# A change to a kernel

A Trainium2 kernel in raw Bass for eight cores. Each change is traced through the code before it is run; then its result is given, and at the end why.

## The inputs

From the reference program:

~~~python
kernel_name = 'mk_decoder_postln_d2_seqx_r8_d0ede3'
~~~

The reference program's inputs, by name, type and shape, before any split over the cores:

~~~text
x: float32 [16, 64, 512]
ctx_4096: float32 [16, 64, 512]
L0_attn_weight_qkv: float32 [6144, 512]
L0_attn_weight_proj: float32 [512, 4096]
L0_xattn_Wq: float32 [512, 512]
L0_xattn_bq: float32 [512]
L0_xattn_Wk: float32 [512, 512]
L0_xattn_bk: float32 [512]
L0_xattn_Wv: float32 [512, 512]
L0_xattn_bv: float32 [512]
L0_xattn_interference: float32 [16, 4, 4]
L0_xattn_amp: float32 [1]
L0_xattn_Wo: float32 [512, 512]
L0_xattn_bo: float32 [512]
L0_ffn_W_base: float32 [512, 512]
L0_ffn_b_base: float32 [512]
L0_ffn_W_router: float32 [8, 512]
L0_ffn_b_router: float32 [8]
L0_ffn_lora_A: float32 [8, 512, 16]
L0_ffn_lora_B: float32 [8, 16, 512]
L1_attn_Wq: float32 [4096, 512]
L1_attn_Wk: float32 [1024, 512]
L1_attn_Wv: float32 [1024, 512]
L1_attn_Wo: float32 [512, 4096]
L1_xattn_Wq: float32 [512, 512]
L1_xattn_bq: float32 [512]
L1_xattn_Wk: float32 [512, 128]
L1_xattn_bk: float32 [128]
L1_xattn_Wv: float32 [512, 128]
L1_xattn_bv: float32 [128]
L1_xattn_Wo: float32 [512, 512]
L1_xattn_bo: float32 [512]
L1_ffn_router_w: float32 [512, 16]
L1_ffn_router_b: float32 [16]
L1_ffn_router_bias: float32 [16]
L1_ffn_ew1: float32 [16, 512, 128]
L1_ffn_eb1: float32 [16, 128]
L1_ffn_ew2: float32 [16, 512, 128]
L1_ffn_eb2: float32 [16, 128]
L1_ffn_ew3: float32 [16, 128, 512]
L1_ffn_eb3: float32 [16, 512]
L1_ffn_sw1: float32 [512, 256]
L1_ffn_sb1: float32 [256]
L1_ffn_sw2: float32 [512, 256]
L1_ffn_sb2: float32 [256]
L1_ffn_sw3: float32 [256, 512]
L1_ffn_sb3: float32 [512]
~~~

## The kernel

This version passes the check below. Parts that the changes do not touch are left out, as marked.

~~~python
from contextlib import ExitStack
import numpy as np
import concourse.bass as bass
from concourse import mybir
F32 = mybir.dt.float32
F32R = mybir.dt.float32r
ALU = mybir.AluOpType
ACT = mybir.ActivationFunctionType
AX = mybir.AxisListType
CORES = 8
P = 128
SEQ_A, SEQ_B, DM = 16, 64, 512
BATCHES = SEQ_A // CORES
KC = DM // P
# ... lines 15 to 25 left out
BLOCK = 1024
# ... lines 27 to 30 left out
def wait(engine, semaphore, value):
    if value > 0:
        engine.wait_ge(semaphore, value)
def three_pass(pe, out, s_hi, s_lo, m_hi, m_lo, start, stop):
    pe.matmul(out, s_hi, m_hi, start=start, stop=False, skip_group_check=True)
    pe.matmul(out, s_hi, m_lo, start=False, stop=False, skip_group_check=True)
    return pe.matmul(out, s_lo, m_hi, start=False, stop=stop, skip_group_check=True)
# ... lines 38 to 41 left out
class WeightStream:
    def __init__(self, nc, ctx, flat):
        self.nc, self.flat = nc, flat
        self.raw = ctx.enter_context(nc.sbuf_tensor("w_raw", [P, RAW_SLOTS, BLOCK], F32))
        self.w_hi = ctx.enter_context(nc.sbuf_tensor("w_hi", [P, SPLIT_SLOTS, BLOCK], F32R))
        self.w_lo = ctx.enter_context(nc.sbuf_tensor("w_lo", [P, SPLIT_SLOTS, BLOCK], F32R))
# ... lines 48 to 50 left out
        self.widths, self.used_by, self.offset, self.split_at, self.split = [], [], [0], {}, []
        self.n_load = 0
    def block(self, width, used_by, split=False):
        n = len(self.widths)
        self.widths.append(width)
        self.used_by.append(used_by)
        self.offset.append(self.offset[-1] + P * width)
        if split:
            self.split_at[n] = len(self.split)
            self.split.append(n)
        return n
# ... lines 62 to 70 left out
    def arrived(self, engine, n):
        engine.wait_ge(self.loaded[n % RAW_SLOTS], 16 * (n // RAW_SLOTS + 1))
    def high(self, act, n):
        m, w = self.split_at[n], self.widths[n]
        self.arrived(act, n)
        if m >= SPLIT_SLOTS:
            act.wait_ge(*self.used_by[self.split[m - SPLIT_SLOTS]])
        self.nc.scalar.copy(self.w_hi[:, m % SPLIT_SLOTS, 0:w], self.raw[:, n % RAW_SLOTS, 0:w]).then_inc(self.hi_done, 1)
    def low(self, dve, n):
        m, w = self.split_at[n], self.widths[n]
        dve.wait_ge(self.hi_done, m + 1)
        dve.tensor_tensor(self.w_lo[:, m % SPLIT_SLOTS, 0:w], self.raw[:, n % RAW_SLOTS, 0:w],
                          self.w_hi[:, m % SPLIT_SLOTS, 0:w].bitcast(F32), ALU.subtract).then_inc(self.lo_done, 1)
    def ready(self, pe, n):
        if n in self.split_at:
            pe.wait_ge(self.lo_done, self.split_at[n] + 1)
        else:
            self.arrived(pe, n)
    def halves(self, n, start, stop):
        s = self.split_at[n] % SPLIT_SLOTS
        return self.w_hi[:, s, start:stop], self.w_lo[:, s, start:stop]
    def columns(self, n, start, stop):
        return self.raw[:, n % RAW_SLOTS, start:stop]
class Core:
    def __init__(self, nc, ctx, d):
        self.nc, self.d = nc, d
        sb = lambda name, shape, dt=F32: ctx.enter_context(nc.sbuf_tensor(name, shape, dt))
        self.stream = WeightStream(nc, ctx, d["weights"])
        self.x = sb("x", [P, DM])
        self.xT = sb("xT", [P, KC, P])
        self.ident = sb("ident", [P, P])
        self.ctx_raw = sb("ctx_raw", [P, KC, P])
        self.bank = ctx.enter_context(nc.psum_tensor("banks", [P, 8, 512], F32))
        self.sem = lambda name: nc.alloc_semaphore(name=name)
        self.norm_semaphores = [self.sem("norm_" + name) for name in Norm.NAMES]
        self.cross_semaphores = [self.sem("cross_" + name) for name in CrossAttention.NAMES]
        self.still = sb("still", [P, P])
        self.still_set = self.sem("still_set")
        self.eps = sb("eps", [P, 1])
        self.eps_set = self.sem("eps_set")
        self.ident_loaded = self.sem("ident_loaded")
        self.ctx_loaded = self.sem("ctx_loaded")
    def project(self, pe, out, blocks, n, start=True, stop=True, source=None, chunks=range(KC)):
        x = self.xT if source is None else source
        per_block = KC // len(blocks)
        for k in chunks:
            if k % per_block == 0:
                self.stream.ready(pe, blocks[k // per_block])
            col = k % per_block * n
            mm = pe.matmul(out, x[:, k, :], self.stream.columns(blocks[k // per_block], col, col + n),
                           start=start and k == 0, stop=stop and k == KC - 1, skip_group_check=True)
        return mm
    def busy(self, pe, b, n):
        for _ in range(n):
            pe.matmul(self.bank[:, b, 0:P], self.still[:], self.still[:], start=True, stop=True, skip_group_check=True)
    def residual(self, pe, out, start):
        return pe.matmul(out, self.ident[:], self.x[:], start=start, stop=False, skip_group_check=True)
class Norm:
    CHAIN = 6
    HALF = DM // 2
    NAMES = ("step", "dev_done", "normed", "turned", "x_front_done", "x_back_done")
    def __init__(self, core, ctx, name, i, out_bank, turn_banks, out_done):
        self.core, self.nc, self.i = core, core.nc, i
        sb = lambda n, shape: ctx.enter_context(core.nc.sbuf_tensor(f"{name}_{n}", shape, F32))
        self.stats, self.mv = sb("stats", [P, 6]), sb("mv", [P, 2])
        self.neg_half, self.dev, self.rstd, self.newton, self.unused = [sb(n, [P, 1]) for n in ("neg_half", "dev", "rstd", "newton", "unused")]
        self.step, self.dev_done, self.normed, self.turned, self.x_front_done, self.x_back_done = core.norm_semaphores
# ... lines 138 to 140 left out
    def rows(self, dve):
# ... lines 142 to 157 left out
        for h in range(2):
            half = slice(h * self.HALF, (h + 1) * self.HALF)
            nc.vector.tensor_scalar(x[:, half], self.out[:, half], self.mv[:, 0:1], self.rstd[:, 0:1],
                                    ALU.subtract, ALU.mult).then_inc(self.normed, 1)
    def root(self, act, after=None):
# ... lines 163 to 166 left out
    def halves(self, xT, h):
        return xT[:, h * KC // 2:(h + 1) * KC // 2, :].rearrange("p k n -> p (k n)")
# ... lines 169 to 175 left out
    def front(self, act):
        act.wait_ge(self.turned, 2 * self.i + 1)
        self.nc.scalar.copy(self.halves(self.core.xT, 0), self.turn_banks[0]).then_inc(self.x_front_done, 1)
    def back(self, dve):
        dve.wait_ge(self.turned, 2 * self.i + 2)
        self.nc.vector.tensor_copy(self.halves(self.core.xT, 1), self.turn_banks[1]).then_inc(self.x_back_done, 1)
# ... lines 182 to 187 stand in the diff
        self.rows = rows
        self.tensors = {n: ctx.enter_context(core.nc.sbuf_tensor(f"{name}_{n}", [rows.get(n, P), w], F32)) for n, w in widths.items()}
        self.semaphore = core.sem(f"{name}_small_loaded")
        self.loaded = (self.semaphore, 16 * len(widths))
# ... lines 192 to 199 left out
class ColumnAttention:
    def __init__(self, core, ctx):
        self.core, self.nc = core, core.nc
        sb = lambda name, shape, dt=F32, where=ctx: where.enter_context(core.nc.sbuf_tensor(f"l0a_{name}", shape, dt))
        sem = lambda name: core.sem(f"l0a_{name}")
# ... lines 205 to 219 left out
        (self.xq_loaded, self.mask_loaded, self.keys_loaded, self.x_loaded, self.q_done, self.qT_hi_done, self.qT_lo_done, self.absorbed,
         self.qk_even_done, self.qk_odd_done, self.scores_done, self.masked, self.scores_turned, self.top_done, self.shifted, self.exp_done,
         self.total_done, self.inv_done, self.prob_ready, self.zeroed, self.prob_turned, self.pbd_front_done, self.pbd_back_done,
         self.u_front_done, self.u_back_done, self.o_done, self.o_hi_done, self.o_lo_done, self.out_done) = map(sem, names)
        self.averaged = {b: sem(f"averaged{b}") for b in (4, 5, 6, 7)}
        block = core.stream.block
        self.wq, self.wk = {}, {}
        for g in range(GROUPS):
            if g == 0:
                self.wq[g] = [block(DM, (self.q_done, 1)) for _ in range(KC)]
                continue
            first = block(BLOCK, (self.q_done, g + 1))
            if g % 2 == 1:
                self.wk[g // 2] = block(BLOCK, (self.absorbed, KC * (g + 1)), split=True)
            self.wq[g] = [first, block(BLOCK, (self.q_done, g + 1))]
        self.rows = [block(BLOCK, (self.averaged[5], 2 * (i + 1))) for i in range(JS // 2)]
        self.wv, self.wo = [], {}
        for g in range(GROUPS):
            if g % 2 == 0:
                self.wv.append(block(BLOCK, (self.o_done, g + 2)))
            if g > 0:
                self.wo[g - 1] = [block(BLOCK, (self.out_done, 2 * g - 1 + h), split=True) for h in range(2)]
        self.wo[GROUPS - 1] = [block(BLOCK, (self.out_done, 2 * GROUPS - 1 + h), split=True) for h in range(2)]
        self.last = (self.out_done, 2 * GROUPS)
    def sync(self, sp):
        core, d = self.core, self.core.d
        sp.dma_start(core.xT[:].rearrange("p k n -> p (k n)"), d["xqT"]).then_inc(self.xq_loaded, 16)
# ... lines 247 to 256 left out
    def tensor(self, pe):
        core, bank, stream = self.core, self.core.bank, self.core.stream
        def query(g):
            wait(pe, self.qT_lo_done, g - 1)
            per_block = KC // len(self.wq[g])
            for k in range(KC):
                n = self.wq[g][k // per_block]
                if k % per_block == 0:
                    stream.ready(pe, n)
                for h in range(QPG):
                    col = k % per_block * DM + h * HD
                    mm = pe.matmul(bank[:, g % 2, h * P:(h + 1) * P], stream.columns(n, col, col + HD), core.xT[:, k, :],
                                   start=k == 0 and h == 0, stop=k == KC - 1, skip_group_check=True)
            mm.then_inc(self.q_done, 1)
        def absorb(g):
            pe.wait_ge(self.qT_lo_done, g + 1)
            stream.ready(pe, self.wk[g // 2])
            for c in range(KC):
                wait(pe, (self.qk_even_done, self.qk_odd_done)[c % 2], 2 * (g - 1) + c // 2 + 1)
                col = g % 2 * DM + c * P
                w_hi, w_lo = stream.halves(self.wk[g // 2], col, col + P)
                three_pass(pe, bank[:, 4 + c, :], w_hi, w_lo, self.qT_hi[:, g % 2], self.qT_lo[:, g % 2], True, True).then_inc(self.absorbed, 1)
        def scores(q, j):
            wait(pe, self.masked, q - 1)
            for i in range(4):
                pair = QUARTER_PAIRS * q + 4 * j + i
                for c in range(KC):
                    mm = pe.matmul(bank[i * PAIR_KEYS:(i + 1) * PAIR_KEYS, q % 2, j * P:(j + 1) * P],
                                   self.xkT[:, c, pair * PAIR_KEYS:(pair + 1) * PAIR_KEYS],
                                   self.qk[:, c, 4 * pair:4 * pair + 4, :].rearrange("p t h -> p (t h)"),
                                   start=c == 0, stop=c == KC - 1, skip_group_check=True, tile_position=(0, i * PAIR_KEYS))
            if j == 1:
                mm.then_inc(self.scores_done, 1)
        def turn_scores(q):
# ... lines 291 to 293 left out
            wait(pe, self.shifted, q - 1)
# ... lines 295 to 303 left out
        def average(j):
            if j % 2 == 0:
                pe.wait_ge(self.pbd_front_done, j // 2 + 1)
                pe.wait_ge(self.pbd_back_done, j // 2 + 1)
                stream.ready(pe, self.rows[j // 2])
            for c in (2, 3, 0, 1):
                for r in range(2):
                    b, rows = 4 + 2 * (c // 2) + r, slice(64 * r, 64 * (r + 1))
                    if c % 2 == 0:
                        wait(pe, self.u_back_done if c == 2 else self.u_front_done, 2 * (j - 1) + r + 1)
                    col = j % 2 * DM + c * P
                    mm = pe.matmul(bank[:, b, c % 2 * 2 * P:(c % 2 + 1) * 2 * P], stream.columns(self.rows[j // 2], col, col + P)[rows],
                                   self.pbd[rows, j].rearrange("p i n -> p (i n)"), start=True, stop=True,
                                   skip_group_check=True, tile_position=(64 * r, 0))
                    if c % 2 == 1:
                        mm.then_inc(self.averaged[b], 1)
        def values(g):
            wait(pe, self.o_lo_done, g - 1)
            if g % 2 == 0:
                stream.ready(pe, self.wv[g // 2])
            for n, k in enumerate((2, 3, 0, 1)):
# ... lines 325 to 327 left out
                mm = pe.matmul(bank[:, g % 2, :], stream.columns(self.wv[g // 2], col, col + P),
                               self.u[:, k, QPG * g:QPG * (g + 1), :].rearrange("p h n -> p (h n)"),
                               start=n == 0, stop=n == KC - 1, skip_group_check=True)
            mm.then_inc(self.o_done, 1)
        def output(g):
            pe.wait_ge(self.o_lo_done, g + 1)
            for h in range(QPG):
                if h % 2 == 0:
                    stream.ready(pe, self.wo[g][h // 2])
                w_hi, w_lo = stream.halves(self.wo[g][h // 2], h % 2 * DM, (h % 2 + 1) * DM)
                mm = three_pass(pe, bank[:, 2, :], self.oT_hi[:, g % 2, h, :], self.oT_lo[:, g % 2, h, :], w_hi, w_lo,
# ... lines 339 to 390 left out
    def scalar(self, act):
        nc, bank, stream = self.nc, self.core.bank, self.core.stream
        def read_absorbed(g):
            for c in (1, 3):
                act.wait_ge(self.absorbed, KC * g + c + 1)
                nc.scalar.copy(*self.absorbed_keys(g, c)).then_inc(self.qk_odd_done, 1)
        for g in range(GROUPS):
            act.wait_ge(self.q_done, g + 1)
            wait(act, self.absorbed, KC * (g - 1))
            nc.scalar.copy(self.qT_hi[:, g % 2], bank[:, g % 2, :]).then_inc(self.qT_hi_done, 1)
# ... lines 401 to 408 left out
        def read_probs(q):
            act.wait_ge(self.prob_turned, q + 1)
            nc.scalar.copy(*self.diagonal(q, 0))
            nc.scalar.copy(*self.diagonal(q, 1)).then_inc(self.pbd_front_done, 1)
        def read_averages(j):
            for r in range(2):
                act.wait_ge(self.averaged[4 + r], j + 1)
                nc.scalar.copy(*self.averages(j, 0, r)).then_inc(self.u_front_done, 1)
# ... lines 417 to 429 left out
        for g in range(GROUPS):
            act.wait_ge(self.o_done, g + 1)
            wait(act, self.out_done, 2 * (g - 1))
            nc.scalar.copy(*self.by_row(self.oT_hi, g)).then_inc(self.o_hi_done, 1)
            for n in self.next_outputs(g):
                stream.high(act, n)
    def vector_queries(self, dve):
        nc, bank, stream = self.nc, self.core.bank, self.core.stream
# ... lines 438 to 442 left out
        for g in range(GROUPS):
            dve.wait_ge(self.qT_hi_done, g + 1)
            nc.vector.tensor_tensor(self.qT_lo[:, g % 2], bank[:, g % 2, :], self.qT_hi[:, g % 2].bitcast(F32),
                                    ALU.subtract).then_inc(self.qT_lo_done, 1)
# ... lines 447 to 451 left out
    def vector_softmax(self, dve):
        nc, bank = self.nc, self.core.bank
        def mask_scores(q):
            dve.wait_ge(self.scores_done, q + 1)
            wait(dve, self.scores_turned, q - 1)
            nc.vector.tensor_tensor(self.sT[:, q % 2], bank[:, q % 2, 0:2 * P].rearrange("p (j n) -> p j n", j=2),
                                    bcast(self.mask[:], 1, 2), ALU.add).then_inc(self.masked, 1)
        def shift(q):
# ... lines 460 to 463 left out
            nc.vector.tensor_tensor(self.prob[:, q], scores, bcast(self.top[:, q], 2, PAIR_KEYS), ALU.subtract).then_inc(self.shifted, 1)
# ... lines 465 to 501 left out
    def vector_values(self, dve):
        nc, stream = self.nc, self.core.stream
        for n in self.wo[0]:
            stream.low(dve, n)
        for g in range(GROUPS):
            dve.wait_ge(self.o_hi_done, g + 1)
            to, src = self.by_row(self.oT_lo, g)
            nc.vector.tensor_tensor(to, src, self.by_row(self.oT_hi, g)[0].bitcast(F32), ALU.subtract).then_inc(self.o_lo_done, 1)
# ... lines 510 to 518 left out
class CrossAttention:
# ... lines 520 to 524 left out
    def __init__(self, core, ctx, name, mixed, before, small, mix=None):
        self.core, self.nc, self.mixed, self.before, self.small, self.mix = core, core.nc, mixed, before, small, mix
# ... lines 527 to 532 left out
        sb = lambda n, shape, dt=F32: ctx.enter_context(core.nc.sbuf_tensor(f"{name}_{n}", shape, dt))
# ... lines 534 to 554 left out
        self.once, self.past, self.norm = (1, 0, 0) if mixed else (2, DM // 32 // 2, 3)
        block = core.stream.block
# ... lines 557 to 563 left out
    def project_keys(self, pe):
        core = self.core
        pe.wait_ge(core.ctx_loaded, 16)
        core.project(pe, core.bank[:, 0, :], self.wk, DM, source=core.ctx_raw).then_inc(self.k_done, 1)
    def project_values(self, pe, chunks=range(KC)):
        core, bank = self.core, self.core.bank
        mm = core.project(pe, bank[:, 1, 0:self.NV], self.wv, self.NV, source=core.ctx_raw, chunks=chunks)
# ... lines 571 to 576 left out
        bank = self.core.bank
# ... lines 578 to 583 left out
        bank = self.core.bank
# ... lines 585 to 592 left out
    def tensor(self, pe):
        core, bank = self.core, self.core.bank
        pP, pO = bank[:, 4, :], bank[:, 6, :].rearrange("p (c n) -> p c n", c=KC)
        def scores(w):
            wait(pe, self.shifted, self.past + w - 3)
            pe.wait_ge(self.q_ready, self.places + w // 2 + 1)
            for i in range(2):
                place, _, c = self.unit(w, i)
# ... lines 601 to 605 left out
        def turn_probs(w):
            pe.wait_ge(self.prob_ready, self.past + w + 1)
            wait(pe, self.probT_ready, self.past + w)
# ... lines 609 to 611 left out
        def attend(w):
# ... lines 613 to 615 left out
            for i in range(2):
                _, r, c = self.unit(w, i)
# ... lines 618 to 624 left out
        core.project(pe, bank[:, 2, :], self.wq, DM).then_inc(self.q_done, 1)
# ... lines 626 to 656 left out
        core.project(pe, bank[:, 7, :], self.wo, DM, start=False, source=self.oT).then_inc(self.out_done, 1)
    def scalar_keys_rows(self, act):
        nc, bank = self.nc, self.core.bank
        act.wait_ge(self.k_done, self.once)
        nc.scalar.copy(self.k_rows[:], bank[:, 0, :]).then_inc(self.k_read, 1)
    def scalar_value_rows(self, act):
        nc, bank = self.nc, self.core.bank
        if self.mixed:
            act.wait_ge(self.v_done, self.once)
            nc.scalar.copy(self.v_rows[:], bank[:, 1, :]).then_inc(self.v_read, 1)
    def scalar_keys(self, act):
        nc, bank, stream = self.nc, self.core.bank, self.core.stream
# ... lines 669 to 697 left out
    def scalar(self, act):
        nc, core, bank, stream = self.nc, self.core, self.core.bank, self.core.stream
        act.wait_ge(self.q_done, self.once)
        nc.scalar.copy(self.q_rows[:], bank[:, 2, :]).then_inc(self.q_read, 1)
        if self.mixed:
            self.scalar_keys(act)
            self.scalar_values(act)
        def read_probT(w):
            act.wait_ge(self.prob_turned, self.past + w + 1)
            wait(act, self.av_done, self.past + w - 1)
            nc.scalar.copy(self.probT[:, w % 2].rearrange("p i n -> p (i n)"), bank[:, 4, :]).then_inc(self.probT_ready, 1)
        def exponent(w):
            act.wait_ge(self.shifted, self.past + w + 1)
            nc.scalar.activation(self.prob[:, w % 4], self.prob[:, w % 4], ACT.Exp, scale=self.scale).then_inc(self.exp_done, 1)
        for w in range(3):
            exponent(w)
        for w in range(self.W):
            read_probT(w)
            if w + 3 < self.W:
                exponent(w + 3)
        act.wait_ge(self.av_done, self.past + self.W)
        nc.scalar.copy(self.oT[:].rearrange("p c n -> p (c n)"), bank[:, 6, :]).then_inc(self.o_done, 1)
    def vector_context(self, dve):
        nc, bank = self.nc, self.core.bank
# ... lines 722 to 728 left out
        nc, core = self.nc, self.core
# ... lines 730 to 741 left out
    def vector(self, dve):
        nc, core, bank = self.nc, self.core, self.core.bank
        dve.wait_ge(self.q_turned, self.once)
        self.add_bias(self.QT, 4, 2).then_inc(self.qT_done, 1)
        if self.mixed:
            dve.wait_ge(self.v_turned, self.once)
            self.add_bias(self.VT, 5, 1).then_inc(self.vT_done, 1)
            dve.wait_ge(self.q_mixed, self.once)
            queries = bank[:, 7, :].rearrange("p (c n) -> p c n", c=KC)
        else:
            dve.wait_ge(self.qT_done, self.once)
            queries = self.QT[:]
        for place in range(self.U):
            nc.vector.tensor_scalar(self.Qunit[:, :, place, :], queries, self.unit_mask[:, place:place + 1], None,
                                    ALU.mult).then_inc(self.q_ready, 1)
        def soften(ahead, behind):
            if ahead is not None:
                scores = bank[:, ahead % 4, :].rearrange("p (u k) -> p u k", u=8)
                dve.wait_ge(self.scores_done, self.past + ahead + 1)
                nc.vector.tensor_reduce(self.top[:, ahead % 4], scores, AX.X, ALU.max).then_inc(self.top_done, 1)
            if behind is not None:
                dve.wait_ge(self.exp_done, self.past + behind + 1)
                nc.vector.tensor_reduce(self.total[:, behind % 4], self.prob[:, behind % 4], AX.X, ALU.add).then_inc(self.total_done, 1)
            if ahead is not None:
                dve.wait_ge(self.top_done, self.past + ahead + 1)
                wait(dve, self.prob_turned, self.past + ahead - 3)
                nc.vector.tensor_tensor(self.prob[:, ahead % 4], scores, bcast(self.top[:, ahead % 4], 2, SB),
                                        ALU.subtract).then_inc(self.shifted, 1)
            if behind is not None:
                dve.wait_ge(self.total_done, self.past + behind + 1)
                wait(dve, self.prob_ready, self.past + behind - 3)
                nc.vector.reciprocal(self.inv[:, behind % 4], self.total[:, behind % 4]).then_inc(self.inv_done, 1)
        for w in range(self.W + 1):
            soften(w if w < self.W else None, w - 1 if w > 0 else None)
    def gpsimd(self, pool, norm_before):
        nc, core, stream = self.nc, self.core, self.core.stream
# ... lines 778 to 786 left out
class LowRankExperts:
    def __init__(self, core, ctx, name, before, small):
        self.core, self.nc, self.before, self.small = core, core.nc, before, small
        sb = lambda n, shape, dt=F32: ctx.enter_context(core.nc.sbuf_tensor(f"{name}_{n}", shape, dt))
        sem = lambda n: core.sem(f"{name}_{n}")
# ... lines 792 to 796 left out
        (self.x_biased, self.low_rank_done, self.step, self.hw_done, self.hw_turned, self.hwT_done,
         self.base_done, self.out_done) = map(sem, names)
        block = core.stream.block
# ... lines 800 to 803 left out
    def tensor(self, pe):
        core, bank, stream = self.core, self.core.bank, self.core.stream
        core.project(pe, bank[:, 0, 0:2 * P], self.w_low, 2 * P).then_inc(self.low_rank_done, 1)
        core.project(pe, bank[:, 7, :], self.w_base, DM, stop=False).then_inc(self.base_done, 1)
# ... lines 808 to 813 left out
        pe.matmul(bank[:, 7, :], self.hwT[:], stream.columns(self.w_up, 0, DM), start=False, stop=True,
                  skip_group_check=True).then_inc(self.out_done, 1)
    def scalar(self, act):
        nc, bank = self.nc, self.core.bank
        act.wait_ge(self.hw_turned, 1)
        nc.scalar.copy(self.hwT[:], bank[:, 1, 0:P]).then_inc(self.hwT_done, 1)
    def vector(self, dve):
        nc, bank = self.nc, self.core.bank
        def link(n, instruction):
            instruction.then_inc(self.step, 1)
            dve.wait_ge(self.step, n)
        dve.wait_ge(*self.small.loaded)
        dve.wait_ge(self.low_rank_done, 1)
        logits = bank[:, 0, P:2 * P].rearrange("p (e r) -> p e r", r=R0)[:, :, 0]
        link(1, nc.vector.tensor_tensor(self.z[:], logits, self.router_bias[:], ALU.add))
        link(2, nc.vector.max(self.top[:], self.z[:]))
        link(3, nc.vector.tensor_scalar(self.run[:, 0:1], self.top[:, 0:1], -1.0, None, ALU.add))
        for k in range(1, E0):
            link(k + 3, nc.vector.tensor_tensor(self.run[:, k:k + 1], self.run[:, k - 1:k], self.top[:, k:k + 1], ALU.add))
        link(E0 + 3, nc.vector.tensor_tensor(self.run[:], self.run[:], self.inv_k[:], ALU.mult))
        link(E0 + 4, nc.vector.tensor_reduce(self.tau[:], self.run[:], AX.X, ALU.max))
        link(E0 + 5, nc.vector.tensor_scalar(self.weight[:], self.z[:], self.tau[:, 0:1], 0.0, ALU.subtract, ALU.max))
        nc.vector.tensor_tensor(self.hw[:].rearrange("p (e r) -> p e r", r=R0), bank[:, 0, 0:P].rearrange("p (e r) -> p e r", r=R0),
                                bcast(self.weight[:], 2, R0), ALU.mult).then_inc(self.hw_done, 1)
    def gpsimd(self, pool, norm_before):
        nc, core = self.nc, self.core
# ... lines 840 to 842 left out
class RowAttention:
    NQK = (QPG + 1) * P
    def __init__(self, core, ctx, before, small):
        self.core, self.nc, self.before, self.small = core, core.nc, before, small
        sb = lambda name, shape, dt=F32: ctx.enter_context(core.nc.sbuf_tensor(f"l1a_{name}", shape, dt))
        sem = lambda name: core.sem(f"l1a_{name}")
# ... lines 849 to 858 left out
        (self.mask_rounded, self.proj_done, self.rope_read, self.rope_done, self.v_done, self.scores_done, self.top_done, self.shifted,
         self.exp_done, self.total_done, self.inv_done, self.prob_ready, self.prob_turned, self.probT_done, self.av_done,
         self.o_hi_done, self.o_lo_done, self.out_done) = map(sem, names)
        block = core.stream.block
# ... lines 863 to 873 left out
    def tensor(self, pe, cross):
        core, bank, stream = self.core, self.core.bank, self.core.stream
        def project(g):
            to, n = self.projected(g), self.NQK
            if g != 1:
                wait(pe, self.rope_read, g)
                wait(pe, self.v_done, g)
            for k in range(KC):
                if k % 2 == 0:
                    stream.ready(pe, self.wq[g][k // 2])
                for h in range(QPG):
                    col = k % 2 * DM + h * HD
                    pe.matmul(to[:, h * P:(h + 1) * P], stream.columns(self.wq[g][k // 2], col, col + HD), core.xT[:, k, :],
                              start=k == 0 and h == 0, stop=k == KC - 1, skip_group_check=True)
            stream.ready(pe, self.wkv[g])
            for k in range(KC):
                col = k * 2 * HD
                pe.matmul(to[:, n - P:n], stream.columns(self.wkv[g], col, col + HD), core.xT[:, k, :],
                          start=k == 0, stop=k == KC - 1, skip_group_check=True)
                mm = pe.matmul(to[:, n:n + HD], core.xT[:, k, :], stream.columns(self.wkv[g], col + HD, col + 2 * HD),
                               start=False, stop=k == KC - 1, skip_group_check=True)
            mm.then_inc(self.proj_done, 1)
        def scores(g):
            pe.wait_ge(self.rope_done, g + 1)
            wait(pe, self.shifted, g)
            pe.matmul(bank[:, 4, 0:QPG * SB].rearrange("p (h n) -> p h n", h=QPG), self.ident_r[:], bcast(self.mask_r[:], 1, QPG),
                      start=True, stop=False, skip_group_check=True)
            for h in range(QPG):
                for b in range(2):
                    mm = pe.matmul(bank[b * SB:(b + 1) * SB, 4, h * SB:(h + 1) * SB],
                                   self.qkT[:, g % 2, h * P + b * SB:h * P + (b + 1) * SB],
                                   self.qkT[:, g % 2, QPG * P + b * SB:QPG * P + (b + 1) * SB],
                                   start=False, stop=h == QPG - 1, skip_group_check=True)
            mm.then_inc(self.scores_done, 1)
        def turn_probs(g):
            pe.wait_ge(self.prob_ready, g + 1)
            wait(pe, self.probT_done, g)
# ... lines 911 to 914 left out
        def attend(g):
            pe.wait_ge(self.probT_done, g + 1)
            pe.wait_ge(self.v_done, max(g + 1, 2))
            wait(pe, self.o_lo_done, g)
            for b in range(2):
                for odd in range(2):
                    rows = slice(odd * SB, (odd + 1) * SB)
                    to = bank[:, 2 + odd, 0:2 * P].rearrange("p (j b n) -> p j b n", j=2, b=2)[:, :, b, :]
                    mm = pe.matmul(to, self.v[rows, g % 3, odd ^ b, :], self.probT[rows, g % 2, :, b * SB:(b + 1) * SB],
                                   start=b == 0, stop=True, skip_group_check=True, tile_position=(odd * SB, 0))
                    if b == 1:
                        mm.then_inc(self.av_done, 1)
        def output(g, halves=range(2)):
            pe.wait_ge(self.o_lo_done, g + 1)
            for half in halves:
                stream.ready(pe, self.wo[g][half])
                for h in (2 * half, 2 * half + 1):
                    w_hi, w_lo = stream.halves(self.wo[g][half], h % 2 * DM, (h % 2 + 1) * DM)
                    mm = three_pass(pe, bank[:, 7, :], self.oT_hi[:, g % 2, h, :], self.oT_lo[:, g % 2, h, :], w_hi, w_lo,
                                    False, g == GROUPS - 1 and h == QPG - 1)
                mm.then_inc(self.out_done, 1)
        project(0)
        project(1)
        pe.wait_ge(self.mask_rounded, 1)
        for g in range(GROUPS):
            scores(g)
            if g + 2 < GROUPS:
                project(g + 2)
# ... lines 943 to 961 left out
    def scalar(self, act, cross):
        nc, bank, stream = self.nc, self.core.bank, self.core.stream
        def read_v(g):
            act.wait_ge(self.rope_read, g + 1)
            wait(act, self.av_done, 2 * (g - 2))
            v = self.projected(g)[:, self.NQK:self.NQK + HD]
            nc.scalar.copy(self.v[:, g % 3, 0, :], v)
            nc.scalar.copy(self.v[0:SB, g % 3, 1, :], v[SB:P])
            nc.scalar.copy(self.v[SB:P, g % 3, 1, :], v[0:SB]).then_inc(self.v_done, 1)
        def read_attended(g):
            act.wait_ge(self.av_done, 2 * (g + 1))
            wait(act, self.out_done, 2 * (g - 1))
            nc.scalar.copy(*self.attended(self.oT_hi, g)).then_inc(self.o_hi_done, 1)
        act.wait_ge(*self.small.loaded)
        nc.scalar.copy(self.mask_r[:], self.small["mask"][:])
        nc.scalar.copy(self.ident_r[:], self.core.ident[:]).then_inc(self.mask_rounded, 1)
        read_v(0)
        read_v(1)
        for g in range(GROUPS):
            if g > 0:
                read_attended(g - 1)
            act.wait_ge(self.shifted, g + 1)
            nc.scalar.activation(self.prob[:, g % 2], self.prob[:, g % 2], ACT.Exp, scale=float(HD) ** -0.5).then_inc(self.exp_done, 1)
            for n in self.wo[g]:
                stream.high(act, n)
            if g == GROUPS - 2:
                cross.scalar_keys_rows(act)
            act.wait_ge(self.prob_turned, g + 1)
            wait(act, self.av_done, 2 * (g - 1))
            nc.scalar.copy(self.probT[:, g % 2].rearrange("p j n -> p (j n)"), bank[:, 5, 0:2 * P]).then_inc(self.probT_done, 1)
            if g + 2 < GROUPS:
                read_v(g + 2)
        read_attended(GROUPS - 1)
    def attended(self, oT, g):
        return oT[:, g % 2].rearrange("p (j o) n -> p o j n", o=2), self.core.bank[:, 2:4, 0:2 * P].rearrange("p o (j n) -> p o j n", j=2)
    def vector(self, dve, cross):
        nc, bank, stream = self.nc, self.core.bank, self.core.stream
        mid, times = HD // 2, 2 * (QPG + 1)
        def rope(g):
            dve.wait_ge(self.proj_done, g + 1)
            wait(dve, self.rope_done, g - 1)
            qk, cos, sin = [a.rearrange("p (h n) -> p h n", h=times) for a in
                            (self.projected(g)[:, 0:self.NQK], self.by_cos[:, g % 2], self.by_sin[:, g % 2])]
            nc.vector.tensor_tensor(cos, qk, bcast(self.cos[:], 1, times), ALU.mult)
            nc.vector.tensor_tensor(sin[0:mid], qk[mid:HD], bcast(self.sin[mid:HD], 1, times), ALU.mult)
            nc.vector.tensor_tensor(sin[mid:HD], qk[0:mid], bcast(self.sin[0:mid], 1, times), ALU.mult).then_inc(self.rope_read, 1)
        def low_attended(g):
            dve.wait_ge(self.o_hi_done, g + 1)
            to, src = self.attended(self.oT_lo, g)
            nc.vector.tensor_tensor(to, src, self.attended(self.oT_hi, g)[0].bitcast(F32), ALU.subtract).then_inc(self.o_lo_done, 1)
        dve.wait_ge(*self.small.loaded)
        rope(0)
        rope(1)
        for g in range(GROUPS):
            if g > 0:
                low_attended(g - 1)
            scores = bank[:, 4, 0:QPG * SB].rearrange("p (h n) -> p h n", h=QPG)
            dve.wait_ge(self.scores_done, g + 1)
            nc.vector.tensor_reduce(self.top[:, g % 2], scores, AX.X, ALU.max).then_inc(self.top_done, 1)
            dve.wait_ge(self.top_done, g + 1)
            wait(dve, self.prob_turned, g - 1)
            nc.vector.tensor_tensor(self.prob[:, g % 2], scores, bcast(self.top[:, g % 2], 2, SB), ALU.subtract).then_inc(self.shifted, 1)
            dve.wait_ge(self.exp_done, g + 1)
            nc.vector.tensor_reduce(self.total[:, g % 2], self.prob[:, g % 2], AX.X, ALU.add).then_inc(self.total_done, 1)
            dve.wait_ge(self.total_done, g + 1)
            wait(dve, self.prob_ready, g - 1)
            nc.vector.reciprocal(self.inv[:, g % 2], self.total[:, g % 2]).then_inc(self.inv_done, 1)
            for n in self.wo[g]:
                stream.low(dve, n)
            if g + 2 < GROUPS:
                rope(g + 2)
        low_attended(GROUPS - 1)
    def gpsimd(self, pool):
        nc = self.nc
        def rope_add(g):
            pool.wait_ge(self.rope_read, g + 1)
            wait(pool, self.scores_done, g - 1)
# ... lines 1039 to 1047 left out
class RoutedExperts:
    STEPS = 1 + E1 // QUAD
    def __init__(self, core, ctx, name, before, small):
        self.core, self.nc, self.before, self.small = core, core.nc, before, small
        sb = lambda n, shape, dt=F32: ctx.enter_context(core.nc.sbuf_tensor(f"{name}_{n}", shape, dt))
        sem = lambda n: core.sem(f"{name}_{n}")
        self.b1, self.b2, self.b3, self.sb3, self.r_bias, self.s_bias = [small[n] for n in ("b1", "b2", "b3", "sb3", "r_bias", "s_bias")]
        self.before_me = small["before"][:].rearrange("p (i j) -> p i j", i=E1)
        self.score, self.masked, self.rank, self.gate = [sb(n, [P, E1]) for n in ("score", "masked", "rank", "gate")]
        self.stat, self.gmax, self.keep = sb("stat", [P, 1]), sb("gmax", [P, G1]), sb("keep", [P, G1])
# ... lines 1058 to 1078 stand in the diff
        core, bank, stream = self.core, self.core.bank, self.core.stream
        def hidden(s):
            wait(pe, self.a1_done, s - 1)
            wait(pe, self.a2_done, s - 1)
# ... lines 1083 to 1105 stand in the diff
        hidden(1)
        turn_hidden(0)
        for s in range(self.STEPS):
            if s + 2 < self.STEPS:
                hidden(s + 2)
            if s + 1 < self.STEPS:
# ... lines 1112 to 1114 left out
                core.residual(pe, bank[:, 7, :], True)
                pe.wait_ge(self.step, self.GATE_STEPS)
                pe.transpose(bank[0:E1, 6, P:2 * P], self.gate[:], core.ident[:]).then_inc(self.gate_turned, 1)
            output(s)
# ... lines 1119 to 1139 stand in the diff
            taken[0] += 1
            instruction.then_inc(self.step, 1)
            dve.wait_ge(self.step, taken[0])
        def ranks(values, m, out):
# ... lines 1144 to 1150 left out
        def biased(s):
            col, n = self.columns(s)
            h1, h2 = (bank[:, 0, 0:n], bank[:, 0, n:2 * n]) if s == 0 else (bank[:, s % 2, :], bank[:, 2 + s % 2, :])
            dve.wait_ge(self.h_done, 2 * s + 2)
            wait(dve, self.hid_done, s - 1)
            nc.vector.tensor_tensor(self.a1[:, s % 2, 0:n], h1, self.b1[:, col], ALU.add).then_inc(self.a1_done, 1)
            nc.vector.tensor_tensor(self.a2[:, s % 2, 0:n], h2, self.b2[:, col], ALU.add).then_inc(self.a2_done, 1)
        def product(s):
            dve.wait_ge(self.silu_done, s + 1)
            dve.wait_ge(self.a2_done, s + 1)
            wait(dve, self.h_turned, s - 1)
            if s == 0:
                nc.vector.tensor_tensor(self.hid[:, 0, 0:2 * P], self.a1[:, 0, 0:2 * P], self.a2[:, 0, 0:2 * P],
                                        ALU.mult).then_inc(self.hid_done, 1)
                return
            for e in range(QUAD):
                h, expert = slice(e * P, (e + 1) * P), QUAD * (s - 1) + e
                ins = nc.vector.scalar_tensor_tensor(out=self.hid[:, s % 2, h], in0=self.a1[:, s % 2, h],
# ... lines 1169 to 1176 stand in the diff
        link(nc.vector.tensor_reduce(self.stat[:], self.score[:], AX.X, ALU.max))
        link(nc.vector.tensor_scalar(self.score[:], self.score[:], self.stat[:, 0:1], None, ALU.subtract))
        dve.wait_ge(self.exp_done, 1)
        link(nc.vector.tensor_reduce(self.stat[:], self.score[:], AX.X, ALU.add))
# ... lines 1181 to 1187 left out
        link(nc.vector.tensor_tensor(grouped(self.masked), grouped(self.score), bcast(self.keep[:], 2, E1 // G1), ALU.mult))
        link(nc.vector.tensor_tensor(grouped(self.masked), grouped(self.masked), bcast(self.gmax[:], 2, E1 // G1), ALU.add))
        biased(0)
        product(0)
# ... lines 1192 to 1200 stand in the diff
        pool.wait_ge(*norm_before.rows_turned)
        nc.gpsimd.tensor_tensor(core.x[:], core.x[:], self.sb3[:], ALU.add).then_inc(self.x_biased, 1)
def build(nc, d, out):
    with ExitStack() as ctx:
        core = Core(nc, ctx, d)
# ... lines 1206 to 1227 left out
        norm_x1 = Norm(core, ctx, "norm_x1", 4, 7, (5, 6), cross1.last)
        with ExitStack() as c5:
            ffn1 = RoutedExperts(core, c5, "f1", cross1.last, small_f1)
        norm_f1 = Norm(core, ctx, "norm_f1", 5, 7, (2, 3), ffn1.last)
        stored = core.sem("stored")
        stream = core.stream
        with nc.Block() as block:
            @block.sync
            def _(sp):
# ... lines 1237 to 1250 left out
            @block.tensor
            def _(pe):
# ... lines 1253 to 1258 left out
                norm_a0.ready(pe)
# ... lines 1260 to 1263 left out
                norm_x0.ready(pe)
# ... lines 1265 to 1268 left out
                norm_f0.ready(pe)
# ... lines 1270 to 1273 left out
                norm_a1.ready(pe)
                cross1.tensor(pe)
                core.busy(pe, 0, 11)
                norm_x1.turn(pe)
                core.busy(pe, 0, 3)
                norm_x1.ready(pe)
                ffn1.tensor(pe)
            @block.scalar
            def _(act):
# ... lines 1283 to 1293 left out
                attn1.scalar(act, cross1)
                norm_a1.root(act, ACT.Exp)
                norm_a1.front(act)
                cross1.scalar_keys(act)
                cross1.scalar_values(act)
# ... lines 1299 to 1305 stand in the diff
                attn0.vector_queries(dve)
                attn0.vector_softmax(dve)
                cross0.build_mix(dve)
                attn0.vector_values(dve)
                norm_a0.rows(dve)
# ... lines 1311 to 1318 left out
                attn1.vector(dve, cross1)
                cross1.vector_context(dve)
                norm_a1.rows(dve)
                norm_a1.back(dve)
# ... lines 1323 to 1329 stand in the diff
                attn0.gpsimd(pool)
                cross0.gpsimd(pool, norm_a0)
                ffn0.gpsimd(pool, norm_x0)
                attn1.gpsimd(pool)
                cross1.gpsimd(pool, norm_a1)
                ffn1.gpsimd(pool, norm_x1)
# ... lines 1336 to 1338 left out
def _halves(w):
    w = _k_major(w)
    return [w[:, :BLOCK], w[:, BLOCK:]]
# ... lines 1342 to 1346 left out
def _weight_blocks(n):
    blocks = []
    w = n["L0_attn_weight_qkv"].reshape(GROUPS, QPG + 2, HD, DM)
    for g in range(GROUPS):
        if g == 0:
            blocks += np.split(w[g, 0:QPG].reshape(DM, DM).T, KC)
# ... lines 1353 to 1364 left out
def _later_blocks(n):
# ... lines 1366 to 1369 left out
    low, router = n[f + "lora_A"].transpose(1, 0, 2).reshape(DM, P), np.repeat(n[f + "W_router"].T, R0, axis=1)
    blocks.append(_k_major(side(low, router)))
# ... lines 1372 to 1399 left out
def _constants():
# ... lines 1401 to 1405 left out
    low, high = 1024 / 1.0, 1024 / 4.0
    scaled = np.where(wavelen > low, inv / 8.0, inv)
    smooth = (1024 / wavelen - 1.0) / (4.0 - 1.0)
    smoothed = (1.0 - smooth) / 8.0 * inv + smooth * inv
    freq = np.where((wavelen <= low) & (wavelen >= high), smoothed, scaled).astype(np.float32)
# ... lines 1411 to 1430 left out
def _lay_out(inputs):
# ... lines 1432 to 1436 left out
    for layer in range(2):
        o, to = f"L{layer}_xattn_", f"x{layer}_"
# ... lines 1439 to 1474 left out
~~~

## The check

Each version is built for the chip and then run in the instruction-level simulator with its race detector on. The run must end, and the outputs must be finite and agree with the reference within bounds. A version can fail by a data race, a semaphore race, a deadlock, NaN or inf, wrong values, a read of memory that it has not written, or a refusal by the build. The simulator fills memory that was never written with NaN and refuses most reads of bytes that still belong to an earlier tile.

## Change 1, to the kernel above

~~~diff
--- before.py
+++ after.py
@@ -182,6 +182,9 @@
     def ready(self, pe):
         pe.wait_ge(self.x_front_done, self.i + 1)
         pe.wait_ge(self.x_back_done, self.i + 1)
+    def complete(self, engine):
+        engine.wait_ge(self.x_front_done, self.i + 1)
+        engine.wait_ge(self.x_back_done, self.i + 1)
 class Constants:
     def __init__(self, core, ctx, name, widths, rows={}):
         self.d = {n: core.d[f"{name}_{n}"] for n in widths}
@@ -1058,21 +1061,25 @@
         self.cmp, self.same = sb("cmp", [P, E1, E1]), sb("same", [P, E1, E1])
         self.gateT = sb("gateT", [E1, P])
         self.a1, self.a2, self.hid = [sb(n, [P, 2, DM]) for n in ("a1", "a2", "hid")]
-        self.hT = sb("hT", [P, 2, DM])
+        self.xT_hi, self.xT_lo = [sb(n, [P, KC, P], F32R) for n in ("xT_hi", "xT_lo")]
+        self.hT_hi, self.hT_lo = [sb(n, [P, 2, DM], F32R) for n in ("hT_hi", "hT_lo")]
         names = ("x_biased", "r_done", "step", "exp_done", "gate_turned", "gateT_read", "h_done", "a1_done", "a2_done",
-                 "silu_done", "hid_done", "h_turned", "hT_done", "y_done")
+                 "silu_done", "hid_done", "h_turned", "hT_hi_done", "hT_lo_done", "y_done", "x_hi_done", "x_lo_done")
         (self.x_biased, self.r_done, self.step, self.exp_done, self.gate_turned, self.gateT_read, self.h_done,
-         self.a1_done, self.a2_done, self.silu_done, self.hid_done, self.h_turned, self.hT_done, self.y_done) = map(sem, names)
+         self.a1_done, self.a2_done, self.silu_done, self.hid_done, self.h_turned, self.hT_hi_done, self.hT_lo_done, self.y_done, self.x_hi_done, self.x_lo_done) = map(sem, names)
         block = core.stream.block
         self.wr = [block(KC * P, (self.r_done, 1))]
         self.w12, self.w3 = {}, {}
         for s in range(self.STEPS + 2):
             if s < self.STEPS:
-                self.w12[s] = [block(BLOCK, (self.h_done, 2 * s + 1 + (i // 2 if s else 1))) for i in range(2 if s == 0 else 4)]
+                self.w12[s] = [block(BLOCK, (self.h_done, 2 * s + 1 + (i // 2 if s else 1)), split=s >= 2 and i < 2)
+                               for i in range(2 if s == 0 else 4)]
             if s >= 2:
-                self.w3[s - 2] = [block(BLOCK, (self.y_done, s - 1)) for _ in range(1 if s == 2 else 2)]
+                self.w3[s - 2] = [block(BLOCK, (self.y_done, s - 1), split=True) for _ in range(1 if s == 2 else 2)]
         self.last = (self.y_done, self.STEPS)
         self.GATE_STEPS = 22
+    def split_behind(self, s):
+        return (self.w12[s + 2][0:2] if s + 2 < self.STEPS else []) + self.w3[s]
     def columns(self, s):
         return (slice(0, 2 * P), 2 * P) if s == 0 else (slice(2 * P + (s - 1) * DM, 2 * P + s * DM), DM)
     def tensor(self, pe):
@@ -1083,23 +1090,32 @@
             if s == 0:
                 core.project(pe, bank[:, 0, :], self.w12[0], DM).then_inc(self.h_done, 2)
             else:
-                core.project(pe, bank[:, s % 2, :], self.w12[s][0:2], DM).then_inc(self.h_done, 1)
+                if s == 1:
+                    core.project(pe, bank[:, 1, :], self.w12[1][0:2], DM).then_inc(self.h_done, 1)
+                else:
+                    pe.wait_ge(self.x_lo_done, 1)
+                    for k in range(KC):
+                        if k % 2 == 0:
+                            stream.ready(pe, self.w12[s][k // 2])
+                        mm = three_pass(pe, bank[:, s % 2, :], self.xT_hi[:, k, :], self.xT_lo[:, k, :],
+                                        *stream.halves(self.w12[s][k // 2], k % 2 * DM, (k % 2 + 1) * DM), k == 0, k == KC - 1)
+                    mm.then_inc(self.h_done, 1)
                 core.project(pe, bank[:, 2 + s % 2, :], self.w12[s][2:4], DM).then_inc(self.h_done, 1)
         def turn_hidden(s):
             pe.wait_ge(self.hid_done, s + 1)
-            wait(pe, self.hT_done, s - 1)
+            wait(pe, self.hT_lo_done, s - 1)
             for e in range(self.columns(s)[1] // P):
                 mm = pe.transpose(bank[:, 4 + s % 2, e * P:(e + 1) * P], self.hid[:, s % 2, e * P:(e + 1) * P], core.ident[:])
             mm.then_inc(self.h_turned, 1)
         def output(s):
-            pe.wait_ge(self.hT_done, s + 1)
+            pe.wait_ge(self.hT_lo_done, s + 1)
             n = self.columns(s)[1] // P
             for e in range(n):
                 if e % 2 == 0:
                     stream.ready(pe, self.w3[s][e // 2])
-                mm = pe.matmul(bank[:, 7, :], self.hT[:, s % 2, e * P:(e + 1) * P],
-                               stream.columns(self.w3[s][e // 2], e % 2 * DM, (e % 2 + 1) * DM),
-                               start=False, stop=s == self.STEPS - 1 and e == n - 1, skip_group_check=True)
+                hT = [a[:, s % 2, e * P:(e + 1) * P] for a in (self.hT_hi, self.hT_lo)]
+                mm = three_pass(pe, bank[:, 7, :], *hT, *stream.halves(self.w3[s][e // 2], e % 2 * DM, (e % 2 + 1) * DM),
+                                False, s == self.STEPS - 1 and e == n - 1)
             mm.then_inc(self.y_done, 1)
         core.project(pe, bank[:, 6, 0:P], self.wr, P).then_inc(self.r_done, 1)
         hidden(0)
@@ -1119,21 +1135,25 @@
             if s == 0:
                 pe.wait_ge(self.gateT_read, 1)
                 pe.matmul(bank[:, 7, :], self.gateT[:], self.b3[:], start=False, stop=False, skip_group_check=True)
-    def scalar(self, act):
-        nc, bank = self.nc, self.core.bank
+    def scalar(self, act, norm):
+        nc, bank, stream = self.nc, self.core.bank, self.core.stream
+        norm.complete(act)
+        nc.scalar.copy(self.xT_hi[:], self.core.xT[:]).then_inc(self.x_hi_done, 1)
         act.wait_ge(self.step, 3)
         nc.scalar.activation(self.score[:], self.score[:], ACT.Exp).then_inc(self.exp_done, 1)
         for s in range(self.STEPS):
             n = self.columns(s)[1]
             act.wait_ge(self.a1_done, s + 1)
             nc.scalar.activation(self.a1[:, s % 2, 0:n], self.a1[:, s % 2, 0:n], ACT.Silu).then_inc(self.silu_done, 1)
+            for block in self.split_behind(s):
+                stream.high(act, block)
             act.wait_ge(self.h_turned, s + 1)
             wait(act, self.y_done, s - 1)
-            nc.scalar.copy(self.hT[:, s % 2, 0:n], bank[:, 4 + s % 2, 0:n]).then_inc(self.hT_done, 1)
+            nc.scalar.copy(self.hT_hi[:, s % 2, 0:n], bank[:, 4 + s % 2, 0:n]).then_inc(self.hT_hi_done, 1)
             if s == 1:
                 act.wait_ge(self.gate_turned, 1)
                 nc.scalar.copy(self.gateT[:], bank[0:E1, 6, P:2 * P]).then_inc(self.gateT_read, 1)
-    def vector(self, dve):
+    def vector(self, dve, norm):
         nc, bank = self.nc, self.core.bank
         taken = [0]
         def link(instruction):
@@ -1169,8 +1189,18 @@
                                                      scalar=self.gate[:, expert:expert + 1], in1=self.a2[:, s % 2, h],
                                                      op0=ALU.mult, op1=ALU.mult)
             ins.then_inc(self.hid_done, 1)
+        def low_hidden(s):
+            n = self.columns(s)[1]
+            for block in self.split_behind(s):
+                self.core.stream.low(dve, block)
+            dve.wait_ge(self.hT_hi_done, s + 1)
+            nc.vector.tensor_tensor(self.hT_lo[:, s % 2, 0:n], bank[:, 4 + s % 2, 0:n], self.hT_hi[:, s % 2, 0:n].bitcast(F32),
+                                    ALU.subtract).then_inc(self.hT_lo_done, 1)
         grouped = lambda a: a[:].rearrange("p (g i) -> p g i", g=G1)
         dve.wait_ge(*self.small.loaded)
+        norm.complete(dve)
+        dve.wait_ge(self.x_hi_done, 1)
+        nc.vector.tensor_tensor(self.xT_lo[:], self.core.xT[:], self.xT_hi[:].bitcast(F32), ALU.subtract).then_inc(self.x_lo_done, 1)
         dve.wait_ge(self.r_done, 1)
         logits = bank[:, 6, 0:P].rearrange("p (e r) -> p e r", r=P // E1)[:, :, 0]
         link(nc.vector.tensor_tensor(self.score[:], logits, self.r_bias[:], ALU.add))
@@ -1192,9 +1222,11 @@
         ranks(self.masked[:], E1, self.rank[:])
         link(nc.vector.scalar_tensor_tensor(out=self.gate[:], in0=self.rank[:], scalar=1.5, in1=self.score[:],
                                             op0=ALU.is_lt, op1=ALU.mult))
+        low_hidden(0)
         for s in range(1, self.STEPS):
             biased(s)
             product(s)
+            low_hidden(s)
     def gpsimd(self, pool, norm_before):
         nc, core = self.nc, self.core
         pool.wait_ge(*self.small.loaded)
@@ -1299,7 +1331,7 @@
                 cross1.scalar(act)
                 norm_x1.root(act, ACT.Exp)
                 norm_x1.front(act)
-                ffn1.scalar(act)
+                ffn1.scalar(act, norm_x1)
                 norm_f1.root(act)
             @block.vector
             def _(dve):
@@ -1323,7 +1355,7 @@
                 cross1.vector(dve)
                 norm_x1.rows(dve)
                 norm_x1.back(dve)
-                ffn1.vector(dve)
+                ffn1.vector(dve, norm_x1)
                 norm_f1.rows(dve)
             @block.gpsimd
             def _(pool):
~~~

### Trace

1. The diff in order:
   - `Norm.complete(engine)`: waits `x_front_done` and `x_back_done` at `i + 1`.
   - Buffers: `hT` (4 KiB a partition) becomes `hT_hi`/`hT_lo` (8 KiB), and `xT_hi`/`xT_lo` (2 KiB each) are new.
   - Semaphores: `hT_done` becomes two; `x_hi_done` and `x_lo_done` are added.
   - Blocks: `w12[s][0:2]` for s >= 2, and every `w3`, become split. `split_behind(s)` lists them.
   - PE: `hidden(s >= 2)` runs three passes for its first half (bank `s % 2`); `turn_hidden` and `output` wait `hT_lo_done`; `output` runs three passes into bank 7.
   - ScalarE: copies `xT_hi`, calls `high` per block, copies `hT_hi`.
   - VectorE: `xT_lo`, then `low_hidden(s)` after each product.
   - Calls pass `norm_x1`.

2. Do the split numbers match the order in which the engines work? `block(..., split=True)` appends to `split`. In the constructor, s = 2 makes w12[2] (first two split), then w3[0] (one block); s = 3 makes w12[3][0:2], then w3[1][0:2]. Counting from base m0: w12[2] is 0,1; w3[0] is 2; w12[3] is 3,4; w3[1] is 5,6; w12[4] is 7,8. `split_behind(0)` gives 0,1,2, `split_behind(1)` gives 3 to 6, and the last two trips give `w3` only. `high` increments `hi_done` in that order and `low` waits `m + 1`, so the counts agree, attention splits being earlier.

3. Are the release values right? `w12[s][0:2]` carries h_done `2s + 1`. hidden(0) adds 2, hidden(1) adds 1+1, so hidden(2)'s first half brings 5 = 2*2+1. The single increment comes after all k. `w3[s]` carries y_done `s + 1`, incremented after the last pass of output(s). A split slot is therefore held until PE has used the split; both ScalarE's and VectorE's reads of the raw slot precede PE's `lo_done` wait.

4. The new `xT` halves. ScalarE runs `front`, then `norm.complete(act)` waits 5 on both counters, so the back half by VectorE has landed. It writes `xT_hi` and increments `x_hi_done`. VectorE waits both norm counters and `x_hi_done`, then writes `xT_lo`. PE waits `x_lo_done >= 1` in hidden(2). That implies `xT_hi` too, since VectorE's instruction followed it. norm_f1 shows no `front`, `back` or `ready`, so no later printed write of `xT` meets these reads.

5. Startup cycle? VectorE blocks on `x_hi_done` before the router. ScalarE reaches that copy before its `step >= 3` wait, and needs only norm_x1's two copies, both earlier on their engines. `link` does not count the new subtraction, so step 3 and `GATE_STEPS = 22` still hold.

6. First trip. PE: router, hidden(0), hidden(1), turn_hidden(0). VectorE: biased(0), product(0), ranks, low_hidden(0). ScalarE: Silu(0) after a1_done 1, then `high` on three blocks, then h_turned 1, then hT_hi(0). turn_hidden(0) needs hid_done 1, given by product(0) before low_hidden(0). PE's hidden(2) then needs lo_done for w12[2], which low_hidden(0) gives first. output(0) needs hT_lo_done 1, later in the same function. No cycle.

7. Second trip, where PE ends iteration 0 with `wait_ge(self.gateT_read, 1)`. ScalarE increments `gateT_read` only after Silu(1), highs on w12[3] and w3[1], and hT_hi(1). Could those highs need hidden(3), which PE issues after the gate wait? For split slots, w3[1] has numbers 5,6 and w12[3] has 3,4; the dependency exists if SPLIT_SLOTS is 2 or 3. With four slots number 6 needs number 2, w3[0], y_done 1, and number 5 needs number 1, h_done 5. Both come before PE's gate wait.

8. The same question for raw slots. Stream order: w12[3] is n..n+3, w3[1] is n+4, n+5. Arrival of n+5 needs block n+5-RAW_SLOTS released; with six or more slots that is w3[0] or older, and with three it would be an unsplit w12[3] block, a cycle. The definitions of RAW_SLOTS and SPLIT_SLOTS are left out. Nothing printed shows small values, so the cycle stays a risk and is not a finding.

9. Rest of the second trip: product(1) needs silu_done 2, ahead of the highs; turn_hidden(1) needs hid_done 2; the gate transpose needs step 22, reached before low_hidden(0). hT_hi(1) waits h_turned 2, and turn_hidden(1) comes before the gate wait.

10. Middle trip, s = 2. ScalarE's highs on w12[4] and w3[2] with four slots need numbers 3,4 (h_done 7, hidden(3)) and then 5,6 (y_done 2). PE in iteration 1 does hidden(3), whose lo came from low_hidden(1), then turn_hidden(2) on product(2), then output(1) on hT_lo_done 2. product(2) needs Silu(2), which precedes the highs. Progress holds. At the last trip only `w3` remains, and output(STEPS-2) does not wait on it.

11. Buffer and bank reuse. hT_hi(s) waits y_done `s - 1`, so output(s-2) has left slot `s % 2`. hT_lo(s) comes behind `hT_hi_done s + 1` and inherits it. Bank `4 + s % 2`: ScalarE's read, then VectorE's, ordered by that semaphore; turn_hidden(s) waits hT_lo_done `s - 1`, after both reads of trip s-2. The Trainium skill's PSUM page reports a collision even for two engines' reads of one bank and quadrant; here the reads cannot overlap. ScalarE's next PSUM reads use the other bank or bank 6.

12. Accumulation and operands. In hidden(s), `start` is true only in the first pass at k = 0, and `three_pass` sets stop only in its third. Bank 7 stays started by `residual(..., True)`; every output passes start False. The F32R operands are written by `scalar.copy` and by a subtract with `.bitcast(F32)`, as for `w_hi` and `w_lo`; PE receives F32R on both sides. Shapes: `xT_hi` and `xT_lo` are `[P, KC, P]`; slices 128 wide stationary, 512 moving, one bank.

13. Values. hi*hi + hi*lo + lo*hi drops only lo*lo. The router still uses full F32 `project`, so the choice of experts does not move. Shared step 0 and w12[1] keep F32, and no block is both split and passed to `project`: `w12[s][2:4]` is unsplit.

14. Space: +8 KiB a partition in the ffn1 scope; the total cannot be formed from printed lines. Three more semaphores net; the skill gives 256 on the core, of which some are reserved, and the printed lists stay below.

15. Weighing: the riskiest new access is ScalarE's `high` on w3[1] before `gateT_read`; it closes through y_done 1 and h_done 5 if there are at least four split and six raw slots. Left-out constants and space carry the doubt. The forecast is a pass, with deadlock as the alternative.

Verdict before the run: it passes the check (chance of passing: 77 in 100).

### Result

The version passed the check. It also gave the right result on a Trainium2 chip.

## Why change 1 passed

A near version failed with a data race:

~~~text
RaceCondition: Single-core race (core 0)
READ(xT) without proper synchronization with prior op WRITE(xT) which is Activation instruction #208, but this READ is only synchronized with Activation instructions through #206.
Prior Instruction I-2765 : ACT TensorCopy wait:S[norm_turned]>=9 out=[dt.float32@xT_set:[[512, 128], [1, 256]]] in=[dt.float32@banks_set+2560:[[4096, 128], [1, 256]]]  update:S[norm_x_front_done]++1
Current Instruction I-2766 : ACT TensorCopy out=[dt.float32r@f1_xT_hi_set:[[512, 128], [1, 512]]] in=[dt.float32@xT_set:[[512, 128], [1, 512]]]  update:S[f1_x_hi_done]++1
~~~

From that version to this one:

~~~diff
--- before.py
+++ after.py
@@ -183,4 +183,7 @@
         pe.wait_ge(self.x_front_done, self.i + 1)
         pe.wait_ge(self.x_back_done, self.i + 1)
+    def complete(self, engine):
+        engine.wait_ge(self.x_front_done, self.i + 1)
+        engine.wait_ge(self.x_back_done, self.i + 1)
 class Constants:
     def __init__(self, core, ctx, name, widths, rows={}):
@@ -1133,6 +1136,7 @@
                 pe.wait_ge(self.gateT_read, 1)
                 pe.matmul(bank[:, 7, :], self.gateT[:], self.b3[:], start=False, stop=False, skip_group_check=True)
-    def scalar(self, act):
+    def scalar(self, act, norm):
         nc, bank, stream = self.nc, self.core.bank, self.core.stream
+        norm.complete(act)
         nc.scalar.copy(self.xT_hi[:], self.core.xT[:]).then_inc(self.x_hi_done, 1)
         act.wait_ge(self.step, 3)
@@ -1150,5 +1154,5 @@
                 act.wait_ge(self.gate_turned, 1)
                 nc.scalar.copy(self.gateT[:], bank[0:E1, 6, P:2 * P]).then_inc(self.gateT_read, 1)
-    def vector(self, dve):
+    def vector(self, dve, norm):
         nc, bank = self.nc, self.core.bank
         taken = [0]
@@ -1195,4 +1199,5 @@
         grouped = lambda a: a[:].rearrange("p (g i) -> p g i", g=G1)
         dve.wait_ge(*self.small.loaded)
+        norm.complete(dve)
         dve.wait_ge(self.x_hi_done, 1)
         nc.vector.tensor_tensor(self.xT_lo[:], self.core.xT[:], self.xT_hi[:].bitcast(F32), ALU.subtract).then_inc(self.x_lo_done, 1)
@@ -1327,5 +1332,5 @@
                 norm_x1.root(act, ACT.Exp)
                 norm_x1.front(act)
-                ffn1.scalar(act)
+                ffn1.scalar(act, norm_x1)
                 norm_f1.root(act)
             @block.vector
@@ -1351,5 +1356,5 @@
                 norm_x1.rows(dve)
                 norm_x1.back(dve)
-                ffn1.vector(dve)
+                ffn1.vector(dve, norm_x1)
                 norm_f1.rows(dve)
             @block.gpsimd
~~~

The place most easily broken is the new read of `core.xT` at the head of `ffn1.scalar`. `norm_x1.front(act)` writes the first half of `xT` on ScalarE just before it, with no printed wait between that write and `nc.scalar.copy(self.xT_hi[:], self.core.xT[:])` other than `norm.complete(act)`. That call waits `x_front_done` and `x_back_done` at `self.i + 1`, which is 5 for `norm_x1`, so both ScalarE's half and VectorE's half have landed.

The near version lacked the call. Its message names the pair: I-2765, the copy that increments `norm_x_front_done`, and I-2766, the `f1_xT_hi` copy, which carries no wait. The read was synchronized only through Activation #206, while the write is #208. Being next on the same engine did not count as order; the message decides this. For VectorE the Trainium skill's VectorE page measures stale same-engine reads without a semaphore, and the same for a ScalarE accumulator output used as the next instruction's `scale` operand; a ScalarE copy read by the next ScalarE copy is not measured there.

The near version also lacked the wait on `x_back_done` ahead of that copy, and VectorE's `norm.complete(dve)` before `xT_lo`. The message names only the front half; a race on the back half is likely but not run.

The trace in hindsight. The forecast was right. Step 4 decided it: it found both counters at 5 before ScalarE's copy and carried the order on through `x_hi_done` and `x_lo_done`. Its words on ScalarE stressed the back half; the front half, on the same engine, is the one the near run reported.

Step 13 is too wide on step 0: its `w12[0]` projection keeps F32, but `w3[0]` is split and `output(0)` runs three passes. The counts recheck: split numbers 0,1,2 then 3 to 6; `h_done` 5 after the first half of hidden(2); `y_done` `s + 1`.

Steps 7 and 8 rested on the left-out `SPLIT_SLOTS` and `RAW_SLOTS`, and step 14 on unprinted space. The pass settles those doubts: no cycle arose and the buffers fit. Step 15 ranked the `high` on `w3[1]` as riskier than the `xT` read.

To carry over. When a change adds a read of a buffer that the same engine wrote in its preceding instruction, look for a wait that covers that write, such as one on its own completion semaphore, or an explicit drain, as well as a wait on the other engine's half; queue order does not satisfy the check.
